# Layer-0 attention: how the bf16 query and key parts pass through DRAM scratch into the stacked score operands

A Trainium2 kernel in raw Bass, reviewed for correctness before it was run.

## The reference

~~~python
import numpy as np
import jax
import jax.numpy as jnp
def _softmax(x, axis=-1):
    return jax.nn.softmax(x, axis=axis)
def _gelu(x):
    return jax.nn.gelu(x, approximate=True)
def _silu(x):
    return jax.nn.silu(x)
def _sigmoid(x):
    return jax.nn.sigmoid(x)
def _layernorm(x, axis=-1, eps=1e-05):
    m = jnp.mean(x, axis=axis, keepdims=True)
    v = jnp.var(x, axis=axis, keepdims=True)
    return (x - m) / jnp.sqrt(v + eps)
def _scatter_add(tgt, idx, src, axis=0):
    return tgt.at[idx].add(src)
def _segment_sum(src, seg, n):
    return jax.ops.segment_sum(src, seg, n)
kernel_name = 'mk_recurrent_d2_jaxref_r8_5a5467'
def setup_inputs(seed: int=0):
    np.random.seed(seed)
    _w = jnp.asarray
    def _L0_attn_setup():
        import jax, jax.numpy as jnp
        import numpy as np
        D_MODEL = 256
        NUM_HEADS = 32
        NUM_KV_GROUPS = 8
        D_K = D_MODEL // NUM_HEADS
        KV_DIM = D_K * NUM_KV_GROUPS
        B, S = (2, 256)
        key = jax.random.key(seed)
        ks = jax.random.split(key, 9)
        sd = 1.0 / np.sqrt(D_MODEL).astype(np.float32)
        return {'x': jax.random.normal(ks[0], (B, S, D_MODEL), jnp.float32), 'wq': jax.random.normal(ks[1], (D_MODEL, D_MODEL), jnp.float32) * sd, 'bq': jnp.zeros((D_MODEL,), jnp.float32), 'wk': jax.random.normal(ks[2], (D_MODEL, KV_DIM), jnp.float32) * sd, 'bk': jnp.zeros((KV_DIM,), jnp.float32), 'wv': jax.random.normal(ks[3], (D_MODEL, KV_DIM), jnp.float32) * sd, 'bv': jnp.zeros((KV_DIM,), jnp.float32), 'wo': jax.random.normal(ks[4], (D_MODEL, D_MODEL), jnp.float32) * sd, 'bo': jnp.zeros((D_MODEL,), jnp.float32)}
    _L0_attn_in = _L0_attn_setup()
    def _L0_ffn_setup():
        import jax, jax.numpy as jnp
        import numpy as np
        from jax import lax
        D_MODEL = 256
        D_CROSS = 1024
        D_RETR = 128
        D_PRIV = 128
        N_EXPERTS = 2048
        N_HEADS = 8
        K_PER_HEAD = 8
        NUM_KEYS = int(np.sqrt(N_EXPERTS))
        BATCH, SEQ = (2, 256)
        key = jax.random.key(seed)
        ks = jax.random.split(key, 10)
        s = 0.02
        return {'hidden_states': jax.random.normal(ks[0], (BATCH, SEQ, D_MODEL), jnp.float32), 'W_up': jax.random.normal(ks[1], (D_CROSS, D_MODEL), jnp.float32) * s, 'b_up': jnp.zeros((D_CROSS,), jnp.float32), 'W_down': jax.random.normal(ks[2], (D_PRIV, D_CROSS), jnp.float32) * s, 'b_down': jnp.zeros((D_PRIV,), jnp.float32), 'W_q': jax.random.normal(ks[3], (D_RETR * N_HEADS, D_PRIV), jnp.float32) * s, 'keys': jax.random.normal(ks[4], (N_HEADS, NUM_KEYS, 2, D_RETR // 2), jnp.float32) * s, 'down_embed': jax.random.normal(ks[5], (N_EXPERTS, D_PRIV), jnp.float32) * s, 'up_embed': jax.random.normal(ks[6], (N_EXPERTS, D_MODEL), jnp.float32) * s}
    _L0_ffn_in = _L0_ffn_setup()
    def _L1_attn_setup():
        import jax, jax.numpy as jnp
        import numpy as np
        B, T, C = (2, 256, 256)
        H, KVH = (16, 4)
        HD = C // H
        REP = H // KVH
        def _alibi_slopes(n_head):
            start = 2.0 ** (-2.0 ** (-(np.log2(n_head) - 3.0)))
            return jnp.asarray([start ** (i + 1) for i in range(n_head)], jnp.float32)
        key = jax.random.key(seed)
        ks = jax.random.split(key, 4)
        sc = 0.02
        return {'x': jax.random.normal(ks[0], (B, T, C), jnp.float32), 'Wq': jax.random.normal(ks[1], (C, C), jnp.float32) * sc, 'Wkv': jax.random.normal(ks[2], (C, HD * KVH * 2), jnp.float32) * sc, 'Wo': jax.random.normal(ks[3], (C, C), jnp.float32) * sc, 'bo': jnp.zeros((C,), jnp.float32)}
    _L1_attn_in = _L1_attn_setup()
    def _L1_ffn_setup():
        import jax, jax.numpy as jnp
        import numpy as np
        EPS = 1e-07
        def per_token_quant_int8(x, eps=EPS):
            absmax = jnp.max(jnp.abs(x), axis=-1, keepdims=True)
            scale = jnp.maximum(absmax, eps) / 127.0
            q = jnp.clip(jnp.round(x / scale), -128, 127).astype(jnp.int8)
            return (q, scale)
        key = jax.random.key(seed)
        k1, k2, k3, k4 = jax.random.split(key, 4)
        B, S, IN, OUT = (4, 512, 256, 256)
        x = jax.random.normal(k1, (B, S, IN), dtype=jnp.float32)
        weight = jax.random.randint(k2, (OUT, IN), -127, 128, dtype=jnp.int32).astype(jnp.int8)
        w_scale = jax.random.uniform(k3, (OUT, 1), dtype=jnp.float32) * 0.01 + 0.0001
        bias = jax.random.normal(k4, (OUT,), dtype=jnp.float32)
        return {'x': x, 'weight': weight, 'w_scale': w_scale, 'bias': bias}
    _L1_ffn_in = _L1_ffn_setup()
    _d = {'L0_attn_x': _L0_attn_in['x'], 'L0_attn_wq': _L0_attn_in['wq'], 'L0_attn_bq': _L0_attn_in['bq'], 'L0_attn_wk': _L0_attn_in['wk'], 'L0_attn_bk': _L0_attn_in['bk'], 'L0_attn_wv': _L0_attn_in['wv'], 'L0_attn_bv': _L0_attn_in['bv'], 'L0_attn_wo': _L0_attn_in['wo'], 'L0_attn_bo': _L0_attn_in['bo'], 'L0_ffn_W_up': _L0_ffn_in['W_up'], 'L0_ffn_b_up': _L0_ffn_in['b_up'], 'L0_ffn_W_down': _L0_ffn_in['W_down'], 'L0_ffn_b_down': _L0_ffn_in['b_down'], 'L0_ffn_W_q': _L0_ffn_in['W_q'], 'L0_ffn_keys': _L0_ffn_in['keys'], 'L0_ffn_down_embed': _L0_ffn_in['down_embed'], 'L0_ffn_up_embed': _L0_ffn_in['up_embed'], 'L1_attn_Wq': _L1_attn_in['Wq'], 'L1_attn_Wkv': _L1_attn_in['Wkv'], 'L1_attn_Wo': _L1_attn_in['Wo'], 'L1_attn_bo': _L1_attn_in['bo'], 'L1_ffn_weight': _L1_ffn_in['weight'], 'L1_ffn_w_scale': _L1_ffn_in['w_scale'], 'L1_ffn_bias': _L1_ffn_in['bias']}
    _x0 = _d['L0_attn_x']
    _d['L0_attn_x'] = jax.random.normal(jax.random.fold_in(jax.random.key(seed), 1), (4, 256, 256), dtype=_x0.dtype)
    del _x0
    return _d
def reference(L0_attn_x, L0_attn_wq, L0_attn_bq, L0_attn_wk, L0_attn_bk, L0_attn_wv, L0_attn_bv, L0_attn_wo, L0_attn_bo, L0_ffn_W_up, L0_ffn_b_up, L0_ffn_W_down, L0_ffn_b_down, L0_ffn_W_q, L0_ffn_keys, L0_ffn_down_embed, L0_ffn_up_embed, L1_attn_Wq, L1_attn_Wkv, L1_attn_Wo, L1_attn_bo, L1_ffn_weight, L1_ffn_w_scale, L1_ffn_bias):
    def _L0_attn_ref(x, wq, bq, wk, bk, wv, bv, wo, bo):
        import jax, jax.numpy as jnp
        import numpy as np
        D_MODEL = 256
        NUM_HEADS = 32
        NUM_KV_GROUPS = 8
        D_K = D_MODEL // NUM_HEADS
        KV_DIM = D_K * NUM_KV_GROUPS
        B, S = (2, 256)
        b, s, _ = x.shape
        Q = (x @ wq + bq).reshape(b, s, NUM_HEADS, D_K).transpose(0, 2, 1, 3)
        K = (x @ wk + bk).reshape(b, s, NUM_KV_GROUPS, D_K).transpose(0, 2, 1, 3)
        V = (x @ wv + bv).reshape(b, s, NUM_KV_GROUPS, D_K).transpose(0, 2, 1, 3)
        kv_repeat = NUM_HEADS // NUM_KV_GROUPS
        K_rep = jnp.repeat(K, kv_repeat, axis=1)
        V_rep = jnp.repeat(V, kv_repeat, axis=1)
        scale = 1.0 / jnp.sqrt(jnp.asarray(D_K, x.dtype))
        attn_scores = jnp.einsum('bhqd,bhkd->bhqk', Q, K_rep) * scale
        attn_weights = jax.nn.softmax(attn_scores, axis=-1)
        context = jnp.einsum('bhqk,bhkd->bhqd', attn_weights, V_rep)
        context = context.transpose(0, 2, 1, 3).reshape(b, s, D_MODEL)
        return context @ wo + bo
    def _L0_ffn_ref(hidden_states, W_up, b_up, W_down, b_down, W_q, keys, down_embed, up_embed):
        import jax, jax.numpy as jnp
        import numpy as np
        from jax import lax
        D_MODEL = 256
        D_CROSS = 1024
        D_RETR = 128
        D_PRIV = 128
        N_EXPERTS = 2048
        N_HEADS = 8
        K_PER_HEAD = 8
        NUM_KEYS = int(np.sqrt(N_EXPERTS))
        BATCH, SEQ = (2, 256)
        b, t, _ = hidden_states.shape
        act = jax.nn.silu
        h = act(jnp.einsum('btd,cd->btc', hidden_states, W_up) + b_up)
        h = jnp.einsum('btc,pc->btp', h, W_down) + b_down
        q = jnp.einsum('btp,rp->btr', h, W_q)
        q = q.reshape(b, t, 2, N_HEADS, D_RETR // 2).transpose(2, 0, 1, 3, 4)
        sim = jnp.einsum('pbthn,hkpn->pbthk', q, keys)
        scores, idx = lax.top_k(sim, K_PER_HEAD)
        sx, sy = (scores[0], scores[1])
        ix, iy = (idx[0], idx[1])
        all_scores = (sx[..., :, None] + sy[..., None, :]).reshape(b, t, N_HEADS, K_PER_HEAD * K_PER_HEAD)
        all_indices = (ix[..., :, None] * NUM_KEYS + iy[..., None, :]).reshape(b, t, N_HEADS, K_PER_HEAD * K_PER_HEAD)
        sc, pk = lax.top_k(all_scores, K_PER_HEAD)
        indices = jnp.take_along_axis(all_indices, pk, axis=-1)
        de = down_embed[indices]
        ue = up_embed[indices]
        z = jnp.einsum('btd,bthkd->bthk', h, de)
        z = act(z * jax.nn.softmax(sc, axis=-1))
        out = jnp.einsum('bthk,bthkd->btd', z, ue)
        return out
    def _L1_attn_ref(x, Wq, Wkv, Wo, bo):
        import jax, jax.numpy as jnp
        import numpy as np
        B, T, C = (2, 256, 256)
        H, KVH = (16, 4)
        HD = C // H
        REP = H // KVH
        def _alibi_slopes(n_head):
            start = 2.0 ** (-2.0 ** (-(np.log2(n_head) - 3.0)))
            return jnp.asarray([start ** (i + 1) for i in range(n_head)], jnp.float32)
        Bv, Tv, Cv = x.shape
        q = (x @ Wq).reshape(Bv, Tv, H, HD).transpose(0, 2, 1, 3)
        k, v = jnp.split(x @ Wkv, 2, axis=-1)
        k = k.reshape(Bv, Tv, KVH, HD).transpose(0, 2, 1, 3)
        v = v.reshape(Bv, Tv, KVH, HD).transpose(0, 2, 1, 3)
        qg = q.reshape(Bv, REP, KVH, Tv, HD)
        scores = jnp.einsum('brgtd,bgsd->brgts', qg, k) / jnp.sqrt(jnp.float32(HD))
        idx = jnp.arange(Tv)
        diff = (idx[None, :] - idx[:, None]).astype(jnp.float32)
        slopes = _alibi_slopes(H).reshape(REP, KVH)
        bias = jnp.tril(diff)[None, None] * slopes[:, :, None, None]
        causal = idx[None, :] <= idx[:, None]
        scores = jnp.where(causal[None, None, None], scores + bias[None], -jnp.inf)
        attn = jax.nn.softmax(scores, axis=-1)
        out = jnp.einsum('brgts,bgsd->brgtd', attn, v)
        out = out.reshape(Bv, H, Tv, HD).transpose(0, 2, 1, 3).reshape(Bv, Tv, Cv)
        return out @ Wo + bo
    def _L1_ffn_ref(x, weight, w_scale, bias):
        import jax, jax.numpy as jnp
        import numpy as np
        EPS = 1e-07
        def per_token_quant_int8(x, eps=EPS):
            absmax = jnp.max(jnp.abs(x), axis=-1, keepdims=True)
            scale = jnp.maximum(absmax, eps) / 127.0
            q = jnp.clip(jnp.round(x / scale), -128, 127).astype(jnp.int8)
            return (q, scale)
        q, in_scale = per_token_quant_int8(x)
        acc = jnp.einsum('bsk,nk->bsn', q, weight, preferred_element_type=jnp.int32)
        out = acc.astype(jnp.float32) * in_scale * w_scale[:, 0] + bias
        return out.astype(jnp.float16)
    x = L0_attn_x
    xn = _layernorm(x, axis=-1)
    s = _L0_attn_ref(xn, L0_attn_wq, L0_attn_bq, L0_attn_wk, L0_attn_bk, L0_attn_wv, L0_attn_bv, L0_attn_wo, L0_attn_bo)
    g = _silu(_L0_ffn_ref(xn, L0_ffn_W_up, L0_ffn_b_up, L0_ffn_W_down, L0_ffn_b_down, L0_ffn_W_q, L0_ffn_keys, L0_ffn_down_embed, L0_ffn_up_embed))
    x = x + s * g
    xn = _layernorm(x, axis=-1)
    s = _L1_attn_ref(xn, L1_attn_Wq, L1_attn_Wkv, L1_attn_Wo, L1_attn_bo)
    g = _silu(_L1_ffn_ref(xn, L1_ffn_weight, L1_ffn_w_scale, L1_ffn_bias))
    x = x + s * g
    return x
_drawn_inputs = setup_inputs
def setup_inputs(seed=0):
    import zlib
    import numpy as np
    out = dict(_drawn_inputs(seed))
    spreads = {'L0_attn_bq': (0.0, 0.8),
     'L0_attn_bk': (0.0, 2.0),
     'L0_attn_bv': (0.0, 0.8),
     'L0_attn_bo': (0.0, 2.0),
     'L0_ffn_b_up': (0.0, 0.8),
     'L0_ffn_b_down': (0.0, 0.8),
     'L1_attn_bo': (0.0, 0.8)}
    factors = {'L0_attn_wq': 8.0,
     'L0_attn_wk': 8.0,
     'L0_attn_wv': 8.0,
     'L0_attn_wo': 8.0,
     'L0_ffn_W_up': 8.0,
     'L0_ffn_W_down': 8.0,
     'L0_ffn_W_q': 8.0,
     'L0_ffn_keys': 8.0,
     'L0_ffn_down_embed': 8.0,
     'L0_ffn_up_embed': 8.0,
     'L1_attn_Wq': 39.96,
     'L1_attn_Wkv': 8.0,
     'L1_attn_Wo': 8.0,
     'L1_ffn_w_scale': 8.0,
     'L1_ffn_bias': 8.0}
    for name, (base, spread) in spreads.items():
        noise = np.random.default_rng([zlib.crc32(name.encode()), seed]).standard_normal(out[name].shape)
        drawn = base * np.exp(spread * noise) if base else spread * noise
        out[name] = jnp.asarray(drawn.astype(out[name].dtype))
    for name, factor in factors.items():
        out[name] = (out[name] * factor).astype(out[name].dtype)
    return out
~~~

## The kernel before

This version passed the check below.

Parts that the change does not touch are left out, as marked.

~~~python
import concourse.bass as bass
from concourse import mybir
from concourse.alu_op_type import AluOpType as ALU
from contextlib import ExitStack
F32 = mybir.dt.float32
BF16 = mybir.dt.bfloat16
F16 = mybir.dt.float16
I32 = mybir.dt.int32
U32 = mybir.dt.uint32
I8 = mybir.dt.int8
ACT = mybir.ActivationFunctionType
AX = mybir.AxisListType
P = 128
B, S, D = 4, 256, 256
TT = S // P
DC = D // P
H0, KV0, HD0 = 32, 8, 8
H1, KV1, HD1 = 16, 4, 16
VD = KV0 * HD0
HEADS, WIDTH = (H0, H1), (HD0, HD1)
PARTS = 3
PAIRS = [(a, c) for a in range(PARTS) for c in range(PARTS)]
MAX_AT = P - PARTS
CLEARED_FROM = 64
LANE, SLOPE, FIRST = 32, 1, 2
WIN, LEAD = 32, HD0 + 1
QUAD = P // WIN
QUADS = (H0 // QUAD, H1 // QUAD)
UNITS = (H0, QUADS[1] * 3)
IN_HALF = ((H0 // 2, H0 // 2), (QUADS[1], 2 * QUADS[1]))
AT_ONCE = 2
OUT_BLOCKS = 4
PRODUCTS = tuple(n // AT_ONCE for n in UNITS)
FIRST_HALF = tuple(n // AT_ONCE for n, _ in IN_HALF)
CROSS, PRIV = 1024, 128
CB = CROSS // P
FH, TOP, NK, KD = 8, 8, 45, 64
NH = FH // 2
ROW = PRIV + D
FIRST_HEADS = 3
GROUPS = TT * FH
HALF = TOP // 2
ON_DVE = (3, 3, 3, 5)
ON_PE_MOST = TOP - min(ON_DVE)
RING, PROBS, BANKS = 8, 4, 5
FACTORS = 4
HEAD_SETS = [(0, 0, FH), (1, 0, FH), (0, 0, 1), (0, 1, FIRST_HEADS), (0, FIRST_HEADS, FH)]
TOPS = [(b, n) for b in range(B) for n in ((2, 3, 4, 1) if b == 0 else (0, 1))]
LN_EPS = 1e-5
Q_EPS = 1e-7
ROUND = 1.5 * 2.0 ** 23
RSQRT_SEED = float(0x5F3759DF)
NEWTON = 3
MASKED = -3.0e38
PE_PLAN = """
    fold:0.0 norm0:0.0 up:0.0 up:0.1 up:0.2 up:0.3 fold:0.1 norm0:0.1 down:0.0 sim:0.0 up:0.4 up:0.5 up:0.6 up:0.7 qkv0:0.0
    down:0.1 keep:0.0 sim:0.1 add:0.0 add:0.1 max0:0.0 max0:0.1 max0:0.2 max0:0.3 max0:0.4 max0:0.5 add:0.2 max0:0.6 max0:0.7
# ... lines 58 to 98 left out
ACT_PLAN = """
# ... lines 100 to 133 left out
DVE_PLAN = """
# ... lines 135 to 157 left out
    topp:3.0 zs:0.36 lift1:0.1 acc:0.36 topl:3.0 dots:0.37 over1:0.0 topw:3.0 zs:0.37 topv:3.1 acc:0.37 dots:0.38 topi:3.1
    zs:0.38 out1:0.0 acc:0.38 topp:3.1 dots:0.39 topl:3.1 zs:0.39 norm1:1.0 acc:0.39 dots:0.40 mix:2.0 topw:3.1 zs:0.40 acc:0.40
    dots:0.41 zs:0.41 acc:0.41 dots:0.42 zs:0.42 acc:0.42 over1:0.1 dots:0.43 zs:0.43 acc:0.43 split0:3.0 dots:0.44 over0:2.0
    over0:2.1 zs:0.44 max1:1.0 acc:0.44 max1:1.1 dots:0.45 fin1:0.0 zs:0.45 max1:1.2 acc:0.45 max1:1.3 round1:1.0 res0:2.0
    max0:3.0 max0:3.1 max0:3.2 dots:0.46 max1:1.4 max1:1.5 zs:0.46 acc:0.46 max0:3.3 max0:3.4 max0:3.5 max0:3.6 max0:3.7
    dots:0.47 max0:3.8 max0:3.9 max0:3.10 max0:3.11 max0:3.12 max0:3.13 max0:3.14 max0:3.15 max0:3.16 max0:3.17 zs:0.47
    max0:3.18 acc:0.47 max0:3.19 dots:0.48 max0:3.20 max0:3.21 zs:0.48 max0:3.22 acc:0.48 dots:0.49 max0:3.23 max0:3.24 zs:0.49
    max0:3.25 acc:0.49 max0:3.26 max0:3.27 max0:3.28 max0:3.29 max0:3.30 dots:0.50 mix:2.1 max0:3.31 zs:0.50 lift1:1.0 acc:0.50
    res0:2.1 nm0:3.0 max1:1.6 max1:1.7 dots:0.51 max1:1.8 max1:1.9 zs:0.51 max1:1.10 acc:0.51 max1:1.11 out1:1.0 nm1:1.0
    norm1:2.0 dots:0.52 zs:0.52 acc:0.52 dots:0.53 zs:0.53 acc:0.53 dots:0.54 zs:0.54 acc:0.54 lift1:1.1 dots:0.55 zs:0.55
    acc:0.55 over0:3.0 over0:3.1 mix:3.0 dots:0.56 zs:0.56 acc:0.56 dots:0.57 zs:0.57 acc:0.57 dots:0.58 max1:2.0 max1:2.1
    zs:0.58 over1:1.0 acc:0.58 over1:1.1 max1:2.2 max1:2.3 max1:2.4 dots:0.59 lift1:2.0 max1:2.5 max1:2.6 zs:0.59 max1:2.7
    acc:0.59 fin1:1.0 dots:0.60 res0:3.0 max1:2.8 zs:0.60 max1:2.9 acc:0.60 max1:2.10 max1:2.11 round1:2.0 dots:0.61 nm1:2.0
    zs:0.61 acc:0.61 lift1:2.1 over1:2.0 out1:2.0 dots:0.62 norm1:3.0 zs:0.62 acc:0.62 dots:0.63 zs:0.63 acc:0.63 over1:2.1
    mix:3.1 max1:3.0 res0:3.1 max1:3.1 max1:3.2 max1:3.3 norm1:3.1 fin1:2.0 lift1:3.0 round1:3.0 round1:3.1 max1:3.4 max1:3.5
    max1:3.6 max1:3.7 nm1:3.0 max1:3.8 max1:3.9 max1:3.10 lift1:3.1 max1:3.11 out1:3.0 nm1:3.1 out1:3.1 lift1:3.2 over1:3.0
    fin1:3.0 over1:3.1 fin1:3.1
"""
SP_PLAN = """
    x:0.0 weights:0.0 weights:0.1 weights:0.2 weights:0.3 ones:0.0 res:0.0 x:1.0 store0:0.0 stack0:0.0 x:2.0 x:3.0 store0:1.0
    stack0:1.0 res:1.0 store0:2.0 stack0:2.0 res:2.0 store0:3.0 stack0:3.0 out:0.0 res:3.0 out:1.0 out:2.0 out:3.0 out:3.1
"""
PER_BATCH = {"norm0": 1, "up": CB // 2, "down": 1, "fold": 4, "sim": 2 * TT, "keep": 1, "qkv0": 2, "max0": H0, "nm0": 1,
             "ctx0": TT, "flip0": 1, "proj0": 1, "norm1": 1, "qkv1": 3, "turnq": 1, "quant": 1, "max1": UNITS[1], "nm1": TT,
             "sc0": UNITS[0], "sc1": UNITS[1], "ctx1": TT, "flip1": 1, "proj1": 1}
PER_CALL = dict({k: 1 for k in PER_BATCH}, fold=2, sim=2, qkv0=2, ctx0=TT, max1=2, sc1=2)
def pair_of(n):
    return n // 4, n % 4 // 2, n % 2
def quad_of(n):
    if n < QUADS[1]:
        return n, 0, 0
    k = n - QUADS[1]
    return 2 * (k // 4) + k % 2, 1, k % 4 // 2
def block_of(a):
    return slice(HD0 * PARTS * a, HD0 * PARTS * (a + 1))
def lanes_of(b, n):
    if n == 0:
        return 0, slice(0, P), QUADS[1]
    if b < B - 1:
        return 1, slice(0, P), UNITS[1]
    return 1, slice(P // 2 * (n - 1), P // 2 * n), QUADS[1] * (n + 1)
def first_tiles(b, n):
    return slice(n, n + 1) if b == 0 else slice(0, TT)
def first_columns(b, n):
    at = first_tiles(b, n)
    return slice(P * at.start, P * at.stop)
def tiles_of(b, n):
    return slice(0, TT) if b < B - 1 else slice(n, n + 1)
def columns_of(b, n):
    at = tiles_of(b, n)
    return slice(P * at.start, P * at.stop)
def projections(b, n):
    return 3 * (b + 1) if b < B - 1 else 3 * b + 2 * (n + 1)
def lane(u):
    return slice(LANE * u, LANE * (u + 1))
def read(plan):
    calls = []
    for word in plan.split():
        stage, at = word.split(":")
        b, n = at.split(".")
        calls.append((stage, int(b), int(n)))
    return calls
def before(calls, users):
    last, found = None, {}
    for call in calls:
        if call[0] in users:
            found[call], last = last, call
    return found
class Turns:
    def __init__(self, calls):
        self.bank, self.earlier, order = {}, {}, []
        for stage, b, n in calls:
            for k in range(PER_CALL.get(stage, 0)):
                use = stage, PER_BATCH[stage] * b + PER_CALL[stage] * n + k
                self.bank[use] = len(order) % BANKS
                self.earlier[use] = order[-BANKS] if len(order) >= BANKS else None
                order.append(use)
class Chain:
# ... lines 236 to 253 left out
def build(nc, x, consts, w, tab, out):
    ctx = ExitStack()
    with ctx:
        def sb(name, shape, dt=F32):
            return ctx.enter_context(nc.sbuf_tensor(name, shape, dt))
        def pb(name, shape, dt=F32):
            return ctx.enter_context(nc.psum_tensor(name, shape, dt))
        def sem(name):
            return ctx.enter_context(nc.semaphore(name))
        def full(t):
            return t[tuple(slice(None) for _ in t.shape)]
        PE, ACTE, DVE, SP = read(PE_PLAN), read(ACT_PLAN), read(DVE_PLAN), read(SP_PLAN)
        turns = Turns(PE)
# ... lines 267 to 287 left out
        bk0 = sb("bk0", [P, 1])
        wv0 = sb("wv0", [P, DC, VD])
        bv0 = sb("bv0", [P, VD])
        wo0 = sb("wo0", [P, DC, D])
        bo0 = sb("bo0", [P, D])
        wq1 = sb("wq1", [P, DC, QUAD, P])
        wk1 = sb("wk1", [P, DC, P])
        wv1 = sb("wv1", [P, DC, VD])
        wo1 = sb("wo1", [P, DC, D])
        bo1 = sb("bo1", [P, D])
# ... lines 298 to 313 left out
        sims = sb("sims", [P, TT, 2, 2 * NH * NK])
        top = sb("top", [P, 2, FH, TOP])
        topi = sb("topi", [P, 2, FH, TOP], U32)
        best = sb("best", [P, FH, TOP])
        bestp = sb("bestp", [P, FH, TOP], U32)
        bestij = sb("bestij", [P, 2, FH, TOP], U32)
        hot = sb("hot", [P, 2 * FH, TOP, TOP])
        flat = hot[:, :, :, :].rearrange("p a b c -> p (a b c)")
        sums = flat[:, 0:FH * TOP * TOP].rearrange("p (h n) -> p h n", n=TOP * TOP)
        rest = flat[:, 0:(DC + 1) * S].rearrange("p (c t) -> p c t", t=S)
        zjunk = flat.rearrange("p (k n) -> p k n", n=PRIV)
        picked = sb("picked", [P, 2, FH * TOP])
        sdiff = sb("sdiff", [P, FH, TOP])
        sexp = sb("sexp", [P, FH, TOP])
        ssum = sb("ssum", [P, FH])
        wts = sb("wts", [P, 2, TT, FH, TOP])
        idx = sb("idx", [P, 2, TT, FH * TOP], I32)
        rows = sb("rows", [P, RING, HALF, ROW])
        wqf = rows[:, 0, :, :].rearrange("p k n -> p (k n)")[:, 0:2 * NH * PRIV].rearrange("p (c n) -> p c n", n=PRIV)
        keys = rows[:, 1, 0, :][:, 0:2 * NH * NK].rearrange("p (c k) -> p c k", k=NK)
        z = sb("z", [P, FACTORS, TOP])
        za = sb("za", [P, FACTORS, TOP])
        zt = sb("zt", [P, FACTORS, TOP])
        zs = sb("zs", [P, FACTORS, TOP])
        diag = sb("diag", [P, 2, ON_PE_MOST, P])
        acc = sb("acc", [P, 2, TT, D])
        mixed = sb("mixed", [P, D])
        gate0 = sb("gate0", [P, D])
        qk = sb("qk", [P, DC + 1, S])
        parts = sb("parts", [P, PARTS, DC + 1, S], BF16)
        stackq = sb("stackq", [P, H0, S], BF16)
        stackk = sb("stackk", [P, KV0, S], BF16)
        scratchq = nc.dram_tensor("scratchq", (PARTS, P, DC, S), BF16, kind="Internal").ap()
        scratchk = nc.dram_tensor("scratchk", (PARTS, VD, S), BF16, kind="Internal").ap()
        q1 = sb("q1", [P, QUAD, S])
        k1 = sb("k1", [P, S])
        v0 = sb("v0", [P, TT, (KV0 + 1) * WIN])
        v1 = sb("v1", [P, TT, KV1 * WIN])
        v0at = v0[:, :, 0:KV0 * WIN].rearrange("p t (g r) -> p t g r", r=WIN)[:, :, :, LEAD:LEAD + HD0]
        v0one = v0[:, :, 0:KV0 * WIN].rearrange("p t (g r) -> p t g r", r=WIN)[:, :, :, LEAD + HD0:LEAD + HD0 + 1]
        v1at = v1[:, :, :].rearrange("p t (g r) -> p t g r", r=WIN)[:, :, :, 0:HD1]
        v1one = v1[:, :, :].rearrange("p t (g r) -> p t g r", r=WIN)[:, :, :, HD1:HD1 + 1]
        nmax = sb("nmax", [P, TT, H0])
        nrest = picked[:, :, 0:H0]
        nparts = sb("nparts", [P, TT, PARTS, H0], BF16)
        nmaxT = sb("nmaxT", [PARTS * H0, S], BF16)
        nwide = sb("nwide", [P, TT, QUAD, P])
        nlanes = nwide[:, :, :, :].rearrange("p t j (u r) -> p t j u r", r=LANE)
        nmaxd = sb("nmaxd", [P, QUAD, KV1])
        probs = sb("probs", [P, PROBS, TT * S])
        hs = sb("hs", [P, CB, S])
        rinv = sb("rinv", [P, TT, H0])
        ctxT = sb("ctxT", [P, OUT_BLOCKS, S])
        heads = sb("heads", [P, TT, D])
        headsT = sb("headsT", [P, DC, S])
        proj = sb("proj", [P, 2, TT, D])
        gate1 = sb("gate1", [P, TT, D])
        xres = sb("xres", [P, TT, D])
        x1 = sb("x1", [P, 2, TT, D])
        qf = sb("qf", [P, TT, D])
        xn1, x1T = qf, headsT
        amax = sb("amax", [P, TT])
        qscale = sb("qscale", [P, TT])
        qb = sb("qb", [P, TT, D], BF16)
        qbT = sb("qbT", [P, DC, S], BF16)
        o16 = full(qb).bitcast(F16)
        turn = [pb(f"turn{n}", [P, 512]) for n in range(BANKS)]
        outs = [pb(f"outs{n}", [P, OUT_BLOCKS // 2 * S]) for n in range(2)]
        experts = pb("experts", [P, TT, D])
        start_in, folds_in, ups_in, sims_in, att_in, late_in = sem("start_in"), sem("folds_in"), sem("ups_in"), sem("sims_in"), sem("att_in"), sem("late_in")
        x0_in, x_in, xres_in, out_done, cleared = sem("x0_in"), sem("x_in"), sem("xres_in"), sem("out_done"), sem("cleared")
        halves, ones_in, stacks_cleared = sem("halves"), sem("ones_in"), sem("stacks_cleared")
        filled = {k: sem(f"filled_{k}") for k in PER_BATCH}
        heads_ready = [sem("heads0_ready"), sem("heads1_ready")]
        drained = {k: sem(f"drained_{k}") for k in PER_BATCH if k not in ("ctx0", "ctx1", "sc0", "sc1")}
        drained["ctx0"], drained["ctx1"] = heads_ready
        drained["sc0"], drained["sc1"] = exp_done = [sem("exp0_done"), sem("exp1_done")]
        xn0_ready, hs_ready = sem("xn0_ready"), sem("hs_ready")
        sdiff_ready, sexp_ready, topk_done, wts_ready = sem("sdiff_ready"), sem("sexp_ready"), sem("topk_done"), sem("wts_ready")
        split_ready, stored, stack_in = sem("split_ready"), sem("stored"), sem("stack_in")
        gathered = [sem(f"gathered{n}") for n in range(RING)]
        za_ready, zt_ready, zs_ready = sem("za_ready"), sem("zt_ready"), sem("zs_ready")
        diag_ready, up_done, acc_done, mixed_ready = sem("diag_ready"), sem("up_done"), sem("acc_done"), sem("mixed_ready")
        scores_ready = [filled["sc0"], filled["sc1"]]
        nparts_ready, nmax_in, nmax1_ready = sem("nparts_ready"), sem("nmax_in"), sem("nmax1_ready")
        pv_done = [sem("pv0_done"), sem("pv1_done")]
        ctx_in = [sem("ctx0_in"), sem("ctx1_in")]
        gate_ready, x1_ready = sem("gate_ready"), sem("x1_ready")
        xn1_ready, qb_ready = sem("xn1_ready"), sem("qb_ready")
        o16_ready, gate1_ready, y_ready = sem("o16_ready"), sem("gate1_ready"), sem("y_ready")
        chain = sem("chain")
        loads = [(start_in, [(ident, consts["ident"]), (bup, w["bup"])]),
                 (folds_in, [(keys, w["keys"]), (wqf, w["wqf"])]),
                 (ups_in, [(wup[:, :, 0:CROSS // 2], w["wup"][:, :, 0:CROSS // 2])]),
                 (sims_in, [(wup[:, :, CROSS // 2:CROSS], w["wup"][:, :, CROSS // 2:CROSS]), (wdown, w["wdown"]), (bdown, w["bdown"]),
                            (iota8, consts["iota8"])]),
                 (att_in, [(wq0, w["wq0"]), (bq0, w["bq0"]), (wk0, w["wk0"]), (bk0, w["bk0"]),
                           (wv0, w["wv0"]), (bv0, w["bv0"])]),
                 (late_in, [(wo0, w["wo0"]), (bo0, w["bo0"]), (wq1, w["wq1"]), (wk1, w["wk1"]), (wv1, w["wv1"]),
                            (wo1, w["wo1"]), (bo1, w["bo1"]), (w8, w["w8"]), (wsc, w["wsc"]), (qbias, w["qbias"]),
                            (slopes, consts["slopes"]), (rowk, consts["rowk"]), (posk, consts["posk"]), (maskb, consts["maskb"]), (maskT, consts["maskT"])])]
        START_IN, FOLDS_IN, UPS_IN, SIMS_IN, ATT_IN, LATE_IN = (16 * len(tiles) for _, tiles in loads)
        STACK_IN = 16 * 2 * PARTS
        STORED = 32
        def tokens(t, b):
            return t[bass.ds(b, 1), :, :].rearrange("a (t p) d -> p (a t) d", p=P)
        def tanh_at(b, j):
            if b == 0:
                return th_up[:, 2 + j % 2, :].rearrange("p (a t) -> p a t", t=P)
            return th_up[:, 2 * (j % 2):2 * (j % 2) + 2, :]
        block = ctx.enter_context(nc.Block())
        @block.sync
        def _(sp):
            def load_x(b, _):
                if b == 0:
                    sp.dma_start(xnext[:, 0, :], x[0, 0:P, :]).then_inc(x0_in, 16)
                    load_tiles(0)
                    sp.dma_start(xnext[:, 1, :], x[0, P:S, :]).then_inc(x_in, 16)
                else:
                    sp.wait_ge(xn0_ready, b + 1)
                    sp.dma_start(full(xnext), tokens(x, b)).then_inc(x_in, 16)
            def load_tiles(n):
                arrived, tiles = loads[n]
                for tile, src in tiles:
                    dst = tile if isinstance(tile, bass.AP) else full(tile)
                    sp.dma_start(dst, src).then_inc(arrived, 16)
            def load_weights(_, n):
                for k in (1, 2) if n == 0 else (n + 2,):
                    load_tiles(k)
            def load_ones(_, n):
                r = MAX_AT
                sp.wait_ge(stacks_cleared, 1)
                sp.dma_start(stackk[r:r + PARTS, :, :], consts["ones"]).then_inc(ones_in, 16)
            def load_res(b, _):
                wait_from(sp, x1_ready, TT * b)
                sp.dma_start(full(xres), tokens(x, b)).then_inc(xres_in, 16)
            def store0(b, _):
                sp.wait_ge(split_ready, b + 1)
                sp.dma_start(scratchq.rearrange("a p c t -> p a c t"), parts[:, :, 0:DC, :]).then_inc(stored, 16)
                sp.dma_start(scratchk.rearrange("a p t -> p a t"), parts[0:VD, :, DC, :]).then_inc(stored, 16)
            def stack0(b, _):
                sp.wait_ge(stored, STORED * (b + 1))
                if b == 0:
                    sp.wait_ge(stacks_cleared, 1)
                wait_from(sp, scores_ready[0], UNITS[0] * b)
                for a in range(PARTS):
                    r = block_of(a)
                    src = scratchq[a].rearrange("(d h) c t -> d (h c t)", d=HD0)
                    dst = stackq[r, :, :].rearrange("r h t -> r (h t)")
                    sp.dma_start(dst, src.unsqueeze(1).broadcast_to([HD0, PARTS, src.shape[1]])).then_inc(stack_in, 16)
                    src = scratchk.rearrange("c (d g) t -> d c (g t)", d=HD0)
                    sp.dma_start(stackk[r, :, :].rearrange("r g t -> r (g t)"), src).then_inc(stack_in, 16)
            def store_out(b, n):
                at = tiles_of(b, n)
                sp.wait_ge(y_ready, b + n + 1)
                sp.dma_start(tokens(out, b)[:, at, :], gate1[:, at, :]).then_inc(out_done, 16)
            stages = {"x": load_x, "weights": load_weights, "ones": load_ones, "res": load_res, "store0": store0,
                      "stack0": stack0, "out": store_out}
            for stage, b, n in SP:
                stages[stage](b, n)
            sp.wait_ge(out_done, 16 * (B - 1 + TT))
        @block.gpsimd
        def _(pool):
            nc.gpsimd.memset(full(v0), 0.0)
            nc.gpsimd.memset(full(v1), 0.0).then_inc(cleared, 1)
            pool.wait_ge(cleared, 1)
            nc.gpsimd.memset(v0one, 1.0)
            nc.gpsimd.memset(v1one, 1.0)
            nc.gpsimd.memset(full(nwide), 0.0).then_inc(cleared, 1)
            pool.wait_ge(cleared, 2)
            pool.wait_ge(xn0_ready, 2)
            nc.gpsimd.memset(stackk[CLEARED_FROM:P, :, :], 0.0)
            nc.gpsimd.memset(stackq[CLEARED_FROM:P, :, :], 0.0).then_inc(stacks_cleared, 1)
            for g in range(B * GROUPS):
                b, s = g // GROUPS, g % GROUPS
                t, h = s // FH, s % FH
                for n, (bb, k) in enumerate(TOPS):
                    if bb == b and HEAD_SETS[k][:2] == (t, h):
                        pool.wait_ge(topk_done, n + 1)
                for half in range(2):
                    slot, _, earlier = half_at(g, half)
                    if earlier:
                        of, which = earlier
                        if which == 0 or ON_DVE[of // GROUPS] > HALF:
                            pool.wait_ge(acc_done, of + 1)
                        if which == 1 or ON_DVE[of // GROUPS] < HALF:
                            pool.wait_ge(up_done, of + 1)
                    for c in range(HALF):
                        at = TOP * h + HALF * half + c
                        nc.gpsimd.indirect_dma_start(
                            rows[:, slot, c, :], None, tab,
                            bass.IndirectOffsetOnAxis(ap=idx[:, b % 2, t, at:at + 1], axis=0),
                        ).then_inc(gathered[slot], 16)
        @block.tensor
        def _(pe):
# ... lines 509 to 511 left out
            def bank(stage, n):
# ... lines 513 to 515 left out
                return turn[turns.bank[stage, n]]
            def flip_tiles(ps, src, eye, tiles=slice(0, TT)):
                for t in range(tiles.start, tiles.stop):
                    for c in range(DC):
                        ins = tr(ps[:, c * S + t * P:c * S + (t + 1) * P], src[:, t, c * P:(c + 1) * P], eye)
                return ins
            def norm0(b, n):
# ... lines 523 to 549 left out
            def fold(_, half):
                pe.wait_ge(folds_in, FOLDS_IN)
                banks = [bank("fold", 2 * half + par) for par in range(2)]
                for h in range(NH):
                    for par, ps in enumerate(banks):
                        r, at = slice(KD * par, KD * par + KD), NH * half + h
                        ins = mm(ps[:, h * NK:(h + 1) * NK], wqf[r, at, :], keys[r, at, :], start=True, stop=True)
                ins.then_inc(filled["fold"], 2)
# ... lines 558 to 565 left out
            def keep(b, _):
# ... lines 567 to 570 left out
                ins.then_inc(filled["keep"], 1)
            def values_of(ps, wv, srcT, bias, tiles=slice(0, TT)):
                if bias is not None:
                    mm(ps[:, S:S + TT * VD].rearrange("p (t d) -> p t d", d=VD), full(ident),
                       bias[:, :].unsqueeze(1).broadcast_to([P, TT, VD]), start=True, stop=False)
                for a in range(tiles.start, tiles.stop):
                    for c in range(DC):
                        last = c == DC - 1 and (bias is None or a == TT - 1)
                        ins = mm(ps[:, S + a * VD:S + (a + 1) * VD], srcT[:, c, a * P:(a + 1) * P], wv[:, c, :],
                                 start=(c == 0 and bias is None), stop=last)
                return ins
# ... lines 582 to 633 left out
            def max0(b, m):
                if m == 0:
                    pe.wait_ge(stack_in, STACK_IN * (b + 1))
                ps, r = bank("max0", H0 * b + m), slice(0, MAX_AT)
                for t in range(TT):
                    ins = mm(ps[:, t * S:(t + 1) * S], stackq[r, m, t * P:(t + 1) * P], stackk[r, m // QUAD, :],
                             start=True, stop=True)
                ins.then_inc(filled["max0"], 1)
            def max1(b, n):
                units = [quad_of(AT_ONCE * n + i) for i in range(AT_ONCE)]
                _, tq, tk = units[0]
                if n in (0, FIRST_HALF[1]):
                    if b == 0:
                        pe.wait_ge(halves, 2)
                    pe.wait_ge(drained["qkv1"], projections(b, tq))
                q, k = slice(tq * P, (tq + 1) * P), slice(tk * P, (tk + 1) * P)
                near = tq == tk
                to = [bank("max1", UNITS[1] * b + AT_ONCE * n + i) for i in range(AT_ONCE)]
                for ps in to if near else ():
                    mm(ps[:, :].rearrange("p (j k) -> p j k", k=P), full(identb),
                       maskb[:, :].unsqueeze(1).broadcast_to([P, QUAD, P]), start=True, stop=False)
                for j in range(QUAD):
                    last = j == QUAD - 1
# ... lines 657 to 660 left out
            def nm0(b, _):
# ... lines 662 to 665 left out
                for t in range(TT):
                    ins = tr(ps[0:PARTS * H0, t * P:(t + 1) * P], nparts[:, t, :, :].rearrange("p a h -> p (a h)"), full(identb))
                ins.then_inc(filled["nm0"], 1)
            def nm1(b, n):
# ... lines 670 to 678 left out
            def sc0(b, m):
# ... lines 680 to 684 left out
                hd = QUAD * u + 2 * pair
                mm(bank("sc0", UNITS[0] * b + m)[:, :], stackk[:, u, kc * P:(kc + 1) * P], stackq[:, hd:hd + 2, :],
                   start=True, stop=True).then_inc(scores_ready[0], 1)
            def sc1(b, n):
# ... lines 689 to 692 left out
                elif b == B - 1 and n == FIRST_HALF[1] + QUADS[1] // AT_ONCE:
                    pe.wait_ge(drained["nm1"], TT * b + 3)
                q, k = slice(tq * P, (tq + 1) * P), slice(tk * P, (tk + 1) * P)
                near = tq == tk
                to = [bank("sc1", UNITS[1] * b + AT_ONCE * n + i)[:, :].rearrange("p (j q) -> p j q", q=P) for i in range(AT_ONCE)]
                for ps in to if near else ():
                    mm(ps, full(identb), maskT[:, :].unsqueeze(1).broadcast_to([P, QUAD, P]), start=True, stop=False)
                for ps, (u, _, _) in zip(to, units):
                    mm(ps, k1[lane(u), k], q1[lane(u), :, q], start=not near, stop=True).then_inc(scores_ready[1], 1)
# ... lines 702 to 736 left out
            def ctx1(b, t):
                pe.wait_ge(ctx_in[1], 2 * b + t + 1)
                ps = bank("ctx1", TT * b + t)
                for blk in range(OUT_BLOCKS):
                    src = ctxT[:, 2 * t + blk // 2, blk % 2 * P:(blk % 2 + 1) * P]
                    ins = tr(ps[:, blk * P:(blk + 1) * P], src, full(ident))
                ins.then_inc(filled["ctx1"], 1)
            def flip0(b, _):
# ... lines 745 to 750 left out
            def project(ps, wo, bias, tiles):
                each = ps[:, :].rearrange("p (t d) -> p t d", d=D)
                mm(each[:, tiles, :], full(ident), bias[:, :].unsqueeze(1).broadcast_to([P, tiles.stop - tiles.start, D]),
                   start=True, stop=False)
                for t in range(tiles.start, tiles.stop):
# ... lines 756 to 759 left out
            def proj0(b, _):
                if b == 0:
                    pe.wait_ge(late_in, LATE_IN)
                pe.wait_ge(drained["flip0"], b + 1)
                project(bank("proj0", b), wo0, bo0, slice(0, TT)).then_inc(filled["proj0"], 1)
            def proj1(b, n):
                pe.wait_ge(drained["flip1"], b + n + 1)
# ... lines 767 to 783 left out
        def _(act):
# ... lines 785 to 787 left out
            def bank(stage, n):
                act.wait_ge(filled[stage], n + 1)
                return turn[turns.bank[stage, n]]
            def copy_out(stage, n, dst, cols=512):
                fn(dst, bank(stage, n)[:, 0:cols], ACT.Copy).then_inc(drained[stage], 1)
            def init(_, n):
                if n == 0:
                    act.wait_ge(start_in, START_IN)
                    fn(bup_half[:, :], bup[:, :], ACT.Copy, scale=0.5).then_inc(halves, 1)
                elif n == 1:
                    act.wait_ge(att_in, ATT_IN)
                    fn(identb[:, :], ident[:, :], ACT.Copy)
                    fn(bq0s[:, :], bq0[:, :], ACT.Copy, scale=HD0 ** -0.5).then_inc(halves, 1)
                else:
                    act.wait_ge(late_in, LATE_IN)
# ... lines 803 to 843 left out
            def texp(b, n):
                h = slice(*HEAD_SETS[n][1:])
                act.wait_ge(sdiff_ready, TOPS.index((b, n)) + 1)
                fn(sexp[:, h, :], sdiff[:, h, :], ACT.Exp).then_inc(sexp_ready, 1)
            def qkv0(b, _):
# ... lines 849 to 853 left out
                for a in range(DC):
                    fn(qk[:, a, :], ps[:, a * S:(a + 1) * S], ACT.Identity, bias=bq0s[:, a:a + 1], scale=HD0 ** -0.5)
                wait_from(act, stored, STORED * b)
                for a in range(DC):
                    ins = fn(parts[:, 0, a, :], ps[:, a * S:(a + 1) * S], ACT.Identity, bias=bq0s[:, a:a + 1],
                             scale=HD0 ** -0.5)
                ins.then_inc(drained["qkv0"], 1)
                ps = bank("qkv0", 2 * b + 1)
                fn(qk[:, DC, :], ps[:, 0:S], ACT.Identity, bias=bk0[:, 0:1])
                fn(parts[:, 0, DC, :], ps[:, 0:S], ACT.Identity, bias=bk0[:, 0:1])
                wait_from(act, pv_done[0], PRODUCTS[0] * b)
                fn(v0at, ps[:, S:S + TT * VD].rearrange("p (t g d) -> p t g d", t=TT, d=HD0), ACT.Copy)\
                    .then_inc(drained["qkv0"], 1)
            def qkv1(b, n):
# ... lines 868 to 871 left out
                if part == 0:
                    wait_from(act, scores_ready[1], UNITS[1] * b)
                    wait_from(act, pv_done[1], PRODUCTS[1] * b)
                    fn(k1[:, at], ps[:, at], ACT.Copy)
                    each = ps[:, S:S + TT * VD].rearrange("p (t g d) -> p t g d", t=TT, d=HD1)
                    ins = fn(v1at[:, tiles_of(b, call)], each[:, tiles_of(b, call)], ACT.Copy)
                else:
# ... lines 879 to 885 left out
            def free_headsT(call):
                if call:
                    stage, b, n = call
                    reader, n = {"norm1": ("qkv1", projections(b, n)), "flip0": ("proj0", b + 1), "flip1": ("proj1", b + n + 1)}[stage]
                    act.wait_ge(filled[reader], n)
            def copy_turned(stage, b, n, dst):
                at = columns_of(b, n)
                ps = bank(stage, b + n)[:, 0:DC * S].rearrange("p (c t) -> p c t", t=S)
                fn(dst[:, :, at], ps[:, :, at], ACT.Copy).then_inc(drained[stage], 1)
            def norm1(b, n):
                free_headsT(handed["norm1", b, n])
# ... lines 897 to 940 left out
            def nm0(b, _):
                wait_from(act, scores_ready[0], H0 * b)
                ps = bank("nm0", b)[:, 0:P].bitcast(BF16)
                wait_from(act, nmax_in, 16 * b)
                fn(full(nmaxT), ps[0:PARTS * H0, :], ACT.Copy).then_inc(drained["nm0"], 1)
                act.wait_ge(drained["nm0"], b + 1)
                act.dma_start(stackq[MAX_AT:MAX_AT + PARTS, :, :], full(nmaxT)).then_inc(nmax_in, 16)
            def gate(b, t):
                act.wait_ge(mixed_ready, TT * b + t + 1)
# ... lines 950 to 969 left out
        def _(dve):
            v = nc.vector
            c = Chain(dve, chain)
            handed = before(DVE, ("over0", "over1"))
            def normalise(src, dst, tiles=slice(0, TT)):
                each = range(tiles.start, tiles.stop)
                va, bi, ne, rs = var[:, tiles], bits[:, tiles], newton[:, tiles], rstd[:, tiles]
                for t in each:
                    c.mark(v.bn_stats(stats[:, t, :], src[:, t, :]))
                c.settle()
                for t in each:
# ... lines 981 to 989 left out
                for t in each:
                    ins = v.tensor_scalar(dst[:, t, :], src[:, t, :], mv[:, t, 0:1], rstd[:, t:t + 1],
                                          ALU.subtract, ALU.mult)
                return ins
# ... lines 994 to 1023 left out
            def top_pairs(b, n):
                t, first, end = HEAD_SETS[n]
                hd = slice(first, end)
                hot_free()
                c.link(v.tensor_tensor(
                    sums[:, hd, :].rearrange("p h (i j) -> p h i j", j=TOP),
                    top[:, 0, hd, :].unsqueeze(3).broadcast_to([P, end - first, TOP, TOP]),
                    top[:, 1, hd, :].unsqueeze(2).broadcast_to([P, end - first, TOP, TOP]), ALU.add))
                for h in range(first, end):
                    ins = v.max(best[:, h, :], sums[:, h, :])
# ... lines 1034 to 1036 left out
                c.mark(ins)
                v.tensor_tensor(sdiff[:, hd, :], best[:, hd, :], best[:, hd, 0:1].broadcast_to([P, end - first, TOP]),
                                ALU.subtract).then_inc(sdiff_ready, 1)
                c.settle()
            def top_lookup(b, n):
                t, first, end = HEAD_SETS[n]
                hd = slice(first, end)
                hot_free()
                c.mark(v.tensor_scalar(bestij[:, 0, hd, :], bestp[:, hd, :], 3, None, ALU.logical_shift_right))
                c.mark(v.tensor_scalar(bestij[:, 1, hd, :], bestp[:, hd, :], 7, None, ALU.bitwise_and))
                c.settle()
                whole = end - first == FH
                views = [(slice(0, 2 * FH), full(bestij).rearrange("p a h k -> p (a h) k"), full(topi).rearrange("p a h k -> p (a h) k"),
                          full(picked).rearrange("p a n -> p (a n)"))] if whole else \
                    [(slice(FH * a + first, FH * a + end), bestij[:, a, hd, :], topi[:, a, hd, :], picked[:, a, TOP * first:TOP * end])
                     for a in range(2)]
                shape = [P, 2 * FH if whole else end - first, TOP, TOP]
                for at, of, _, _ in views:
                    c.mark(v.tensor_tensor(hot[:, at, :, :], of.unsqueeze(3).broadcast_to(shape),
                                           iota8[:, :].unsqueeze(1).unsqueeze(1).broadcast_to(shape), ALU.is_equal))
                c.settle()
                for at, _, of, _ in views:
                    c.mark(v.tensor_tensor(hot[:, at, :, :], hot[:, at, :, :], of.unsqueeze(2).broadcast_to(shape), ALU.mult))
                c.settle()
                for at, _, _, to in views:
                    c.mark(v.tensor_reduce(to, hot[:, at, :, :].rearrange("p g k i -> p (g k) i"), AX.X, ALU.add))
                c.settle()
                k = slice(TOP * first, TOP * end)
                v.scalar_tensor_tensor(idx[:, b % 2, t, k], picked[:, 0, k], float(NK), picked[:, 1, k], ALU.mult, ALU.add).then_inc(topk_done, 1)
            def top_weights(b, n):
# ... lines 1067 to 1073 left out
            def split0(b, _):
# ... lines 1075 to 1077 left out
                c.link(v.tensor_copy(parts[:, 1, :, :], rest))
                v.tensor_tensor(parts[:, 2, :, :], rest, parts[:, 1, :, :], ALU.subtract).then_inc(split_ready, 1)
                rest_read[:] = [(split_ready, b + 1)]
            rest_read = []
# ... lines 1082 to 1235 left out
def kernel(**inputs):
# ... lines 1237 to 1291 left out
    def given(name, m):
        m = np.ascontiguousarray(m)
        arrays[name] = m
        return nc.dram_tensor(name, m.shape, mybir.dt.from_np(m.dtype), kind="ExternalInput").ap()
# ... lines 1296 to 1299 left out
    out_ap = nc.dram_tensor("y", (B, S, D), F32, kind="ExternalOutput").ap()
# ... lines 1301 to 1303 left out
~~~

## The change

The float32-like score product is built from three bf16 parts each of Q and K, with all nine part pairs stacked along 72 contraction rows. The rewrite orders those rows as (key part, query part, d), so that each stack block is a plain row-major view of DRAM. The key parts are stored three times in scratch, so the key stack loads in two transfers of 64 and 8 rows. Each 24-row query block becomes one two-dimensional copy in place of a broadcast.

~~~diff
--- before.py
+++ after.py
@@ -20,8 +20,9 @@
 HEADS, WIDTH = (H0, H1), (HD0, HD1)
 PARTS = 3
 PAIRS = [(a, c) for a in range(PARTS) for c in range(PARTS)]
 MAX_AT = P - PARTS
+KEY_ROWS = (slice(0, 64), slice(64, HD0 * PARTS * PARTS))
 CLEARED_FROM = 64
 LANE, SLOPE, FIRST = 32, 1, 2
 WIN, LEAD = 32, HD0 + 1
 QUAD = P // WIN
@@ -187,10 +188,10 @@
     if n < QUADS[1]:
         return n, 0, 0
     k = n - QUADS[1]
     return 2 * (k // 4) + k % 2, 1, k % 4 // 2
-def block_of(a):
-    return slice(HD0 * PARTS * a, HD0 * PARTS * (a + 1))
+def block_of(c):
+    return slice(HD0 * PARTS * c, HD0 * PARTS * (c + 1))
 def lanes_of(b, n):
     if n == 0:
         return 0, slice(0, P), QUADS[1]
     if b < B - 1:
@@ -343,9 +344,9 @@
         parts = sb("parts", [P, PARTS, DC + 1, S], BF16)
         stackq = sb("stackq", [P, H0, S], BF16)
         stackk = sb("stackk", [P, KV0, S], BF16)
         scratchq = nc.dram_tensor("scratchq", (PARTS, P, DC, S), BF16, kind="Internal").ap()
-        scratchk = nc.dram_tensor("scratchk", (PARTS, VD, S), BF16, kind="Internal").ap()
+        scratchk = nc.dram_tensor("scratchk", (PARTS, PARTS, VD, S), BF16, kind="Internal").ap()
         q1 = sb("q1", [P, QUAD, S])
         k1 = sb("k1", [P, S])
         v0 = sb("v0", [P, TT, (KV0 + 1) * WIN])
         v1 = sb("v1", [P, TT, KV1 * WIN])
@@ -412,10 +413,10 @@
                  (late_in, [(wo0, w["wo0"]), (bo0, w["bo0"]), (wq1, w["wq1"]), (wk1, w["wk1"]), (wv1, w["wv1"]),
                             (wo1, w["wo1"]), (bo1, w["bo1"]), (w8, w["w8"]), (wsc, w["wsc"]), (qbias, w["qbias"]),
                             (slopes, consts["slopes"]), (rowk, consts["rowk"]), (posk, consts["posk"]), (maskb, consts["maskb"]), (maskT, consts["maskT"])])]
         START_IN, FOLDS_IN, UPS_IN, SIMS_IN, ATT_IN, LATE_IN = (16 * len(tiles) for _, tiles in loads)
-        STACK_IN = 16 * 2 * PARTS
-        STORED = 32
+        STACK_IN = 16 * (PARTS + len(KEY_ROWS))
+        STORED = 16 * (1 + PARTS)
         def tokens(t, b):
             return t[bass.ds(b, 1), :, :].rearrange("a (t p) d -> p (a t) d", p=P)
         def tanh_at(b, j):
             if b == 0:
@@ -449,21 +450,22 @@
                 sp.dma_start(full(xres), tokens(x, b)).then_inc(xres_in, 16)
             def store0(b, _):
                 sp.wait_ge(split_ready, b + 1)
                 sp.dma_start(scratchq.rearrange("a p c t -> p a c t"), parts[:, :, 0:DC, :]).then_inc(stored, 16)
-                sp.dma_start(scratchk.rearrange("a p t -> p a t"), parts[0:VD, :, DC, :]).then_inc(stored, 16)
+                for a in range(PARTS):
+                    sp.dma_start(scratchk[:, a].rearrange("c p t -> p c t"), parts[0:VD, :, DC, :]).then_inc(stored, 16)
             def stack0(b, _):
                 sp.wait_ge(stored, STORED * (b + 1))
                 if b == 0:
                     sp.wait_ge(stacks_cleared, 1)
                 wait_from(sp, scores_ready[0], UNITS[0] * b)
-                for a in range(PARTS):
-                    r = block_of(a)
-                    src = scratchq[a].rearrange("(d h) c t -> d (h c t)", d=HD0)
-                    dst = stackq[r, :, :].rearrange("r h t -> r (h t)")
-                    sp.dma_start(dst, src.unsqueeze(1).broadcast_to([HD0, PARTS, src.shape[1]])).then_inc(stack_in, 16)
-                    src = scratchk.rearrange("c (d g) t -> d c (g t)", d=HD0)
-                    sp.dma_start(stackk[r, :, :].rearrange("r g t -> r (g t)"), src).then_inc(stack_in, 16)
+                src = scratchk.rearrange("c a (d g) t -> (c a d) (g t)", d=HD0)
+                for r in KEY_ROWS:
+                    sp.dma_start(stackk[r, :, :].rearrange("r g t -> r (g t)"), src[r, :]).then_inc(stack_in, 16)
+                src = scratchq.rearrange("a (d h) c t -> (a d) (h c t)", d=HD0)
+                for c in range(PARTS):
+                    dst = stackq[block_of(c), :, :].rearrange("r h t -> r (h t)")
+                    sp.dma_start(dst, src, max_dma_last_dim=4096).then_inc(stack_in, 16)
             def store_out(b, n):
                 at = tiles_of(b, n)
                 sp.wait_ge(y_ready, b + n + 1)
                 sp.dma_start(tokens(out, b)[:, at, :], gate1[:, at, :]).then_inc(out_done, 16)
~~~

## The check

The check is the build for the chip, then a run in the instruction-level simulator with its race detector on. The run must end, and the outputs must be finite and agree with the reference within bounds. The ways it can end:

A. it passes
B. a data race: two accesses to the same memory (SBUF, PSUM or DRAM) that nothing orders, a PSUM bank conflict among them
C. a semaphore race: a wait that different increments can meet, or an increment or clear that is not ordered with a wait and can change what the wait sees
D. deadlock or hang: instructions wait on each other for ever, whether the build finds the cycle, the simulator stops, or the run times out
E. NaN or inf turns up in an output or on the way
F. wrong values: finite, but they differ from the reference by more than the check allows
G. a read of memory that was never written or still holds another tile's data, or an access out of bounds
H. the build refuses the kernel: no space, an operand or instruction that the hardware rules do not allow, or a check of the builder such as low-precision accumulation
I. the chip stops the program with an error

## The review, before the run

**Row pairing (a mistake here gives wrong values).** `scratchk[:, a]` receives `parts[0:VD, :, DC, :]` for every `a`, so `scratchk[c, a, p, t]` is key part c whatever `a` is.
- The view `"c a (d g) t -> (c a d) (g t)"` has strides of 49152 for c, 16384 for a and 2048 for d. Since 8·2048 = 16384 and 3·16384 = 49152, the merge is exact, and row 24c+8a+d holds key part c of component d.
- The query view `"a (d h) c t -> (a d) (h c t)"` has strides of 65536 for a and 8192 for d. It merges to [24, 8192], and row 8a+d holds query part a.
- `block_of(c)` places this view at 24c, so stack row 24c+8a+d also holds q_a[d]. Every (a, c, d) occurs once.
- Columns are unchanged: 16·2·256 = 32·256 = 8192 for queries and 8·256 = 2048 for keys.
- Only the fp32 summation order differs. `max0` and `sc0` read the same two stacks, so the subtracted maximum stays consistent.

**Coverage.** Key rows 0–63 and 64–71 are written by the two `KEY_ROWS` copies, and query rows by blocks 0–23, 24–47 and 48–71. Rows 72–124 keep the zeros of the memset from `CLEARED_FROM`, and rows 125–127 hold the ones and `nmaxT`. Nothing that `slice(0, MAX_AT)` reads is unwritten.

**Memset against copy.** Rows 64–71 are both zeroed and loaded. At b = 0 the `sp.wait_ge(stacks_cleared, 1)` still precedes every stack copy, keys included.

**Semaphore counts.**
- `stored`: one query store and three key stores give 64 per batch, and `STORED = 16 * (1 + PARTS)` = 64. SP waits for 64(b+1) before reading scratch. ACT waits for 64b before overwriting `parts`, which now covers all four reads.
- `stack_in`: two key and three query copies give 80, and `STACK_IN` = 16·5 = 80. PE waits for 80(b+1) in `max0`.
- Every wait is for the full total of the transfers issued so far, as the Trainium skill's DMA page requires.

**Scratch reuse.** `store0` of batch b+1 waits for `split_ready` at b+2. That follows from the batch's `qkv0` on ACT and PE, and `max0` of batch b on PE has taken the `stack_in` wait. The plans are not in the diff, so this order is the one that already protected both scratch tensors. Reads of both still count into `stack_in`.

**Stack reuse.** `wait_from(sp, scores_ready[0], UNITS[0] * b)` still stands before all five copies. The copies into each stack target disjoint partitions.

**Three key stores in flight together.** They write interleaved DRAM regions: a=0 covers 0–16383, 49152–65535 and 98304–114687, while a=1 starts at 16384. No byte is shared, although the bounding ranges overlap. The two `wup` halves already interleave in the same way in SBUF from unordered loads, so an exact overlap test is the likely one.

**Operands.** Both sides of each copy are bf16 with equal shapes. The SBUF partition is always dim 0, and the old in-partition repeat of the source is gone. Descriptor counts are tiny: 24 rows of 8192 elements in a few pieces each, far below the 65,535 limit in the skill's DMA page. Fully contiguous DRAM sources of 131072 elements, such as `wq1`, presumably already load.

**Deadlock.** No wait is added and no plan changes. SP only issues a different number of transfers between the same waits.

**Least trusted place.** It is `max_dma_last_dim=4096`, an argument that no other visible call uses. If it only cuts the 8192-element row into two runs of 4096, the result is unchanged. It would matter only if the builder did not know the name, or if it split the copy into several instructions with one increment. The interleaved DRAM stores come second.

Chances: A 88%, B 3%, C 1%, D 1%, E 0.5%, F 2%, G 0.5%, H 3.5%, I 0.5%.

Forecast: A.

## The result

The version passed the check. It also gave the right result on a Trainium2 chip.

## Which parts matter

Each of these was run through the same check:

- the change without its part at lines 453 to 453 (from `sp.dma_start(scratchk.rearrange("a p t -> p a t"), parts[0:VD, :, DC, `) of the kernel before: was refused by the build ("ValueError: Input dims and shape must have the same length. input_dims = [["a"], ["p"], ["t"]], input_shape = [3, 3, 64, 256] /   line 1302, in kernel: build(nc, x_ap, c_ap, w_ap, tab_ap, out_ap) /   line 426, in build: @block.sync")
- the change without its part at lines 459 to 465 (from `for a in range(PARTS):`) of the kernel before: was refused by the build ("ValueError: Input dims and shape must have the same length. input_dims = [["c"], ["d", "g"], ["t"]], input_shape = [3, 3, 64, 256] /   line 1303, in kernel: build(nc, x_ap, c_ap, w_ap, tab_ap, out_ap) /   line 426, in build: @block.sync")

## Why

**Which products are summed.** Stack row 24c+8a+d must hold key part c and query part a of the same component d.
- On the key side, `"c a (d g) t -> (c a d) (g t)"` runs over scratch with strides 49152, 16384 and 2048. These merge exactly, since 8·2048 = 16384 and 3·16384 = 49152.
- `scratchk[:, a]` gets the same `parts[0:VD, :, DC, :]` for every a, so the repeat along a is really in DRAM.
- On the query side, `"a (d h) c t -> (a d) (h c t)"` gives row 8a+d. `block_of(c)` places that view at 24c.
- All nine part pairs occur once for each d. The old order was 24a+3d+c, with the same set of pairs, so only the summation order changes.

Swapping c and a in both views would still pair every part with every other, because the set of pairs is symmetric. Swapping them on one side alone would put the same part of both operands on every row, so each part would meet only itself, three times over, which gives finite wrong values (not run). Keeping the old d-major row order on one side alone would multiply unlike components and give finite wrong values (not run).

**Counts.** One query store and three key stores add 64 to `stored`, and `STORED = 16 * (1 + PARTS)` is 64. Two key copies and three query copies add 80 to `stack_in`, and `STACK_IN` is 16·5 = 80.
- With `STORED` left at 32, SP could start the stack copies with stores still in flight (not run).
- With `STACK_IN` left at 96, PE would stop in `max0` of the first batch at 80. SP's next stack copies stand behind `wait_from(sp, scores_ready[0], UNITS[0] * b)`, whose scores need that batch's maxima, so the run would hang (not run).

**One wait per total.** SP itself waits for 64(b+1) in `stack0` before it issues the next batch's stores. No later transfer can therefore fill in for an unfinished one in that wait. This is the full-count rule of the Trainium skill's DMA page.

**Rows 64 to 71.** GpSimd zeroes them from `CLEARED_FROM`, and the second key copy and the last query block then load them. The `sp.wait_ge(stacks_cleared, 1)` stands before all five copies of the first batch. If SP had waited for `stacks_cleared` neither there nor earlier in `load_ones`, the memset and the copies would race on those rows (not run).

**Three stores into one scratch tensor.** No wait stands between them. Their byte ranges interleave, but share no byte: for each c, index a owns its own run of 16384 elements. The race detector accepted this.

**The parts that were left out.** Both partial runs were refused with "Input dims and shape must have the same length". They show that the four-dimensional `scratchk` ties the store and the stack view together. Since the build stopped there, they say nothing about ordering, counts or values.

**Not settled.** No run isolates `max_dma_last_dim=4096`. The pass shows that the builder accepts it and that `stack_in` still comes out right, but not what it does to the descriptors or the time. The reuse of both scratch tensors by the next batch's stores rests partly on plan lines that are left out. The passing race detector is the evidence there.

## On a chip

A simulator pass does not by itself show that copies reading DRAM scratch find the stores landed on silicon: the skill's DMA page says that queue order does not give this, while the full completion count does, and the code waits for that count. Here the chip also gave the right result, which speaks for the runs made and leaves speed unmeasured.

## The review in hindsight

The forecast of A was right. The deciding steps were the stride arithmetic that put key part c and query part a of one d on row 24c+8a+d, and the recount of 64 for `stored` and 80 for `stack_in` against the changed constants.

The doubt over `max_dma_last_dim=4096` was fair, since no visible line settles it; the build accepted it.

Two places are weaker. The scratch-reuse argument, "That follows from the batch's `qkv0` on ACT and PE", leans on plan lines that are left out. The review says so and falls back on the unchanged plans of a version that passed, which is a fair inference but cannot be closed from the printed lines. It could have added a visible fact: SP takes the full `stored` wait in `stack0` before it issues the next `store0`. That orders the stores of two batches with each other, but not the stack copies' reads with the next stores. Also, "the old in-partition repeat of the source" is inaccurate: the old `broadcast_to` repeated a DRAM source over three stack rows.

## What to carry to other kernels

When a transfer is split or merged, recount the increments per batch and compare them with every constant that a wait multiplies; the DMA page's rule is to wait for the full total. When contraction rows are reordered, write the row number of both operands as a formula and check that each product occurs once. When a scratch tensor gains a dimension, check every view of it: here the build refused the change with either the store or the stack view left as it was.
